# A change to a kernel

A Trainium2 kernel in raw Bass. Each change is traced through the code before it is run; then its result is given, and at the end why.

## The reference

~~~python
import numpy as np
import jax
import jax.numpy as jnp
def _softmax(x, axis=-1):
    return jax.nn.softmax(x, axis=axis)
def _gelu(x):
    return jax.nn.gelu(x, approximate=True)
def _silu(x):
    return jax.nn.silu(x)
def _sigmoid(x):
    return jax.nn.sigmoid(x)
def _layernorm(x, axis=-1, eps=1e-05):
    m = jnp.mean(x, axis=axis, keepdims=True)
    v = jnp.var(x, axis=axis, keepdims=True)
    return (x - m) / jnp.sqrt(v + eps)
def _scatter_add(tgt, idx, src, axis=0):
    return tgt.at[idx].add(src)
def _segment_sum(src, seg, n):
    return jax.ops.segment_sum(src, seg, n)
kernel_name = 'mk_adj_preln_d1_adj_r2_a7ce50'
def setup_inputs(seed: int=0):
    np.random.seed(seed)
    _w = jnp.asarray
    def _rec_inputs():
        import jax
        import jax.numpy as jnp
        _gk = jax.random.key(seed)
        x = -0.0005207 + 1.001 * jax.random.normal(jax.random.fold_in(_gk, 1), (8192, 128), jnp.float32)
        _w = (1.0 + jnp.arange(8192, dtype=jnp.float32)) ** (-0.5)
        _w = _w / _w.mean()
        _pij = jnp.clip(0.000488281 * _w[:, None] * _w[None, :], 0.0, 1.0)
        _a = jax.random.uniform(jax.random.fold_in(_gk, 2), (8192, 8192)) < _pij
        _a = jnp.logical_or(_a, jnp.eye(8192, dtype=bool))
        _af = _a.astype(jnp.float32)
        _af = _af * jax.random.uniform(jax.random.fold_in(_gk, 3), (8192, 8192), jnp.float32, 0.05, 1)
        adj = _af
        return (x, adj)
    x, adj = _rec_inputs()
    def _L0_gnn_setup():
        import jax, jax.numpy as jnp
        import numpy as np
        N = 4096
        D_IN = 128
        D_OUT = 128
        key = jax.random.key(seed)
        k1, k2, k3 = jax.random.split(key, 3)
        x = jax.random.normal(k1, (N, D_IN), dtype=jnp.float32)
        adj = jax.random.uniform(k2, (N, N), dtype=jnp.float32)
        W = jax.random.normal(k3, (D_OUT, D_IN), dtype=jnp.float32) * (1.0 / np.sqrt(D_IN))
        return {'x': x, 'adj': adj, 'W': W}
    _L0_gnn_all = _L0_gnn_setup()
    _L0_gnn_in = {k: v for k, v in _L0_gnn_all.items() if k in ('W',)}
    del _L0_gnn_all
    return {'x': x, 'adj': adj, 'L0_gnn_W': _L0_gnn_in['W']}
def reference(x, adj, L0_gnn_W):
    import jax
    import jax.numpy as jnp
    def _L0_gnn_ref(x, adj, W):
        import jax, jax.numpy as jnp
        import numpy as np
        N = 4096
        D_IN = 128
        D_OUT = 128
        A_hat = adj + jnp.eye(adj.shape[0], dtype=adj.dtype)
        d_inv_sqrt = jnp.sum(A_hat, axis=1) ** (-0.5)
        A_norm = d_inv_sqrt[:, None] * A_hat * d_inv_sqrt[None, :]
        support = x @ W.T
        out = A_norm @ support
        return jax.nn.relu(out)
    h = jnp.maximum(_layernorm(x, axis=-1), 0.0)
    x = x + _L0_gnn_ref(h, adj, L0_gnn_W)
    return x
_drawn_inputs = setup_inputs
def setup_inputs(seed=0):
    import zlib
    import numpy as np
    out = dict(_drawn_inputs(seed))
    spreads = {}
    factors = {}
    for name, (base, spread) in spreads.items():
        noise = np.random.default_rng([zlib.crc32(name.encode()), seed]).standard_normal(out[name].shape)
        drawn = base * np.exp(spread * noise) if base else spread * noise
        out[name] = jnp.asarray(drawn.astype(out[name].dtype))
    for name, factor in factors.items():
        out[name] = (out[name] * factor).astype(out[name].dtype)
    return out
~~~

## The kernel

This version passes the check below.

~~~python
import concourse.bass as bass
from concourse import mybir
from contextlib import ExitStack
F32 = mybir.dt.float32
BF16 = mybir.dt.bfloat16
ALU = mybir.AluOpType
ACT = mybir.ActivationFunctionType
AXX = mybir.AxisListType.X
P = 128
Q = 32
NQ = P // Q
SUB = 4
B = P * SUB
M = B // Q
RUN = 4
BAND = 3
RAW = 5
POOL = 14
NACC = 6
EARLY = False
BACKLOG = 20
HELP = 3
US_PER_MB = {1: 4.2, 2: 3.5, 3: 3.2, 4: 3.0}
US_LAND = 2.0
US_BLOCK = 3.45
US_FOLD, US_MIX, US_DEGREE, US_SCALE = 0.9, 0.9, 0.4, 2.4
US_FETCH_LAG = 1.0
class Run:
    def __init__(self, strip, first, width, kept, summed):
        self.strip, self.first, self.width, self.kept, self.summed = strip, first, width, kept, summed
        self.columns = range(first, first + width)
        self.homes = None
        self.number = None
class Plan:
    def __init__(self, G):
        self.G = G
        last_kept = [min(g + BAND, G - 1) for g in range(G)]
        lower, band, far, again = [], [], [], []
        for g in range(G):
            split = g // RUN * RUN
            lower.append([Run(g, a, RUN, True, True) for a in range(0, split, RUN)])
            band.append([Run(g, a, min(RUN, last_kept[g] + 1 - a), True, True)
                         for a in range(split, last_kept[g] + 1, RUN)])
            beyond = range(last_kept[g] + 1, G, RUN)
            far.append([Run(g, a, min(RUN, G - a), False, True) for a in beyond])
            again.append([Run(g, a, min(RUN, G - a), True, False) for a in beyond])
        self.near_runs = [len(lower[g]) + len(band[g]) for g in range(G)]
        self.far_runs = [len(far[g]) for g in range(G)]
        for g in range(G):
            for k, r in enumerate(lower[g] + band[g]):
                r.number = k
            for k, r in enumerate(far[g]):
                r.number = k
        self.has_again = [bool(again[g]) for g in range(G)]
        again = [r for g in range(G) for r in again[g]]
        rows_left = [G] * G
        sums_left = [NQ * (len(lower[g]) + len(band[g]) + len(far[g])) for g in range(G)]
        self.loads = []
        self.blocks = []
        self.sessions = []
        events = []
        ready = [None] * G
        raw_busy = [None] * RAW
        raw_free_at = [0.0] * RAW
        pool_owner = [None] * POOL
        flight, to_turn, to_sum, waiting, units, later = [], [], [], [], [], []
        act_jobs, dve_jobs, pe_jobs = [], [], []
        holder = {}
        bank_free = [(0.0, b, None) for b in range(NACC)]
        parked = set()
        t, step = 10.0, 0.1
        dma = t
        act = dve = pe = 0.0
        run, part, g = None, 0, 0
        started = -1
        finish_at = fetched_at = 0.0
        def put(at, *what):
            events.append((at, len(events), what))
        def known(r):
            return all(ready[b] is not None for b in r.columns)
        def done(n, what, at):
            later.append((at, "raw", (n, what)))
            i = self.loads[n][0].strip
            if what == "sum":
                sums_left[i] -= 1
                if not sums_left[i]:
                    dve_jobs.append((at, US_FOLD, "fold", i))
        def end_session(i, at):
            s = holder.pop(i)
            s["end"] = len(self.blocks) - 1
            if not rows_left[i]:
                s["how"] = "gather"
                dve_jobs.append((at, 0.7, "gather", s["no"]))
            elif i in parked:
                s["how"] = "merge"
                dve_jobs.append((at, 0.7, "merge", s["no"]))
            else:
                s["how"] = "park"
                parked.add(i)
                act_jobs.append((at, 0.6, "park", s["no"]))
        def pick(jobs):
            for k, job in enumerate(jobs):
                if job[0] <= t:
                    return jobs.pop(k)
            return None
        while len(self.blocks) < G * G or dve_jobs or act_jobs or pe_jobs or holder:
            t += step
            assert t < 4000
            for x in [x for x in later if x[0] <= t]:
                later.remove(x)
                if x[1] == "home":
                    pool_owner[x[2]] = None
                else:
                    n, what = x[2]
                    raw_busy[n % RAW].discard(what)
                    if not raw_busy[n % RAW]:
                        raw_busy[n % RAW] = None
                        raw_free_at[n % RAW] = t
            for x in [x for x in flight if x[0] <= t]:
                flight.remove(x)
                n = x[1]
                if self.loads[n][0].kept:
                    to_turn.append(n)
                    if self.loads[n][0].strip in self.loads[n][0].columns:
                        put(t, "eye", n)
                if self.loads[n][0].summed:
                    to_sum.append([n, SUB])
            if dma <= t and raw_busy[len(self.loads) % RAW] is None:
                if run is None:
                    while g < G and not (lower[g] or band[g] or far[g]):
                        g += 1
                    if g < G and g > started:
                        started = g
                        put(t, "x", g)
                        dve_jobs.append((t + 12, 2.2, "normalise", g))
                        dma += 1.2
                    near = {id(r): r for r in [self.loads[n][0] for n in to_turn] + [self.loads[x[1]][0] for x in flight]
                            if r.kept and known(r)}
                    backlog = SUB * (len(units) + sum(r.width for r in near.values()))
                    free = [(lower[h], r) for h in range(g, G if EARLY else min(g + 1, G)) for r in lower[h] if known(r)]
                    if EARLY or g == G:
                        free += [(again, r) for r in again if known(r)]
                    chosen = None
                    if free and (backlog < BACKLOG or g == G or not (far[g] or band[g])):
                        chosen = free[0]
                    elif g < G and far[g]:
                        chosen = (far[g], far[g][0])
                    elif g < G and band[g]:
                        chosen = (band[g], band[g][0])
                    if chosen:
                        chosen[0].remove(chosen[1])
                        run, part = chosen[1], 0
                if run is not None:
                    n = len(self.loads)
                    fetched_at = max(fetched_at, raw_free_at[n % RAW] + US_FETCH_LAG, dma - 5.0)
                    put(fetched_at, "fetch", n)
                    dma = max(dma, t - step) + US_PER_MB[run.width] * run.width / 4
                    raw_busy[n % RAW] = {k for k, on in (("turn", run.kept), ("sum", run.summed)) if on}
                    self.loads.append((run, part))
                    flight.append((dma + US_LAND, n))
                    part += 1
                    if part == NQ:
                        run = None
            if dve <= t:
                job = pick(dve_jobs)
                n = to_turn[0] if to_turn else None
                r = self.loads[n][0] if to_turn else None
                if r is not None and r.homes is None:
                    spare = [k for k in range(POOL) if pool_owner[k] is None]
                    if len(spare) >= r.width:
                        fits = [k for k in spare if all(k + c in spare for c in range(r.width))]
                        r.homes = [fits[0] + c for c in range(r.width)] if fits else spare[:r.width]
                        for k in r.homes:
                            pool_owner[k] = r
                if job:
                    _, took, what, arg = job
                    put(t, what, arg)
                    dve = max(dve, t - step) + took
                    if what == "fold":
                        pe_jobs.append((dve + 0.2, US_MIX, "mix", arg))
                    elif what == "degree":
                        put(dve + 0.2, "scale", arg)
                        ready[arg] = dve + US_SCALE + 0.2
                    elif what == "normalise":
                        put(dve, "spread", arg)
                        act_jobs.append((dve + 1.5, 2.0, "hidden", arg))
                    else:
                        s = self.sessions[arg]
                        bank_free.append((dve, s["bank"], s))
                        if what == "gather":
                            pe_jobs.append((max(dve + 0.2, finish_at), 2.2, "project", s["row"]))
                            finish_at = max(dve + 0.2, finish_at) + 5.0
                elif r is not None and r.homes is not None:
                    put(t, "turn", n)
                    dve = max(dve, t - step) + 0.17 + r.width * B / 960
                    to_turn.pop(0)
                    done(n, "turn", dve)
                    if self.loads[n][1] == NQ - 1:
                        waiting += [(r, c, dve) for c in r.columns]
                elif len(to_sum) > HELP:
                    n = to_sum.pop(1)[0]
                    put(t, "sum", n, None)
                    dve = max(dve, t - step) + 0.14 + self.loads[n][0].width * B / 960
                    done(n, "sum", dve)
            if act <= t:
                job = pick(act_jobs)
                if job:
                    _, took, what, arg = job
                    put(t, what, arg)
                    act = max(act, t - step) + took
                    if what == "park":
                        s = self.sessions[arg]
                        bank_free.append((act, s["bank"], s))
                    elif what == "finish":
                        put(act, "add", arg)
                        put(act + 4.0, "store", arg)
                elif to_sum:
                    x = to_sum[0]
                    n = x[0]
                    put(t, "sum", n, SUB - x[1])
                    act = max(act, t - step) + 0.22 + self.loads[n][0].width * P / 1200
                    x[1] -= 1
                    if not x[1]:
                        to_sum.pop(0)
                        done(n, "sum", act)
            units += [x for x in waiting if ready[x[1]] is not None and max(ready[x[1]], x[2]) <= t]
            waiting = [x for x in waiting if ready[x[1]] is None or max(ready[x[1]], x[2]) > t]
            if pe <= t:
                job = pick(pe_jobs)
                open_bank = [b for b in bank_free if b[0] <= t]
                able = [x for x in units if x[0].strip in holder] if not open_bank else units
                if job:
                    _, took, what, arg = job
                    put(t, what, arg)
                    pe = max(pe, t - step) + took
                    if what == "mix":
                        dve_jobs.append((pe + 0.2, US_DEGREE, "degree", arg))
                    else:
                        put(pe - 5.0, "again_x", arg)
                        act_jobs.append((pe + 0.2, 1.9, "finish", arg))
                elif able:
                    x = able[0]
                    units.remove(x)
                    r, c = x[:2]
                    i = r.strip
                    if i not in holder:
                        open_bank.sort(key=lambda b: b[0])
                        bank_free.remove(open_bank[0])
                        s = dict(no=len(self.sessions), row=i, bank=open_bank[0][1], former=open_bank[0][2],
                                 begin=len(self.blocks))
                        self.sessions.append(s)
                        holder[i] = s
                    s = holder[i]
                    put(t, "block", len(self.blocks))
                    home = r.homes[c - r.first]
                    self.blocks.append((r, c, s, home))
                    pe = max(pe, t - step) + US_BLOCK
                    later.append((pe, "home", home))
                    rows_left[i] -= 1
                    if not rows_left[i]:
                        end_session(i, pe + 0.2)
            for i in list(holder):
                idle = not any(x[0].strip == i for x in units)
                soon = any(x[0].strip == i for x in waiting)
                if len(holder) == NACC and idle and not soon and not any(b[0] <= t + 4 for b in bank_free):
                    end_session(i, max(t, pe) + 0.2)
                elif idle and not soon and rows_left[i] and self.done_with(i, g, again, rows_left[i]):
                    end_session(i, max(t, pe) + 0.2)
        self.timeline = [what for _, _, what in sorted(events)]
        self.us = t
    def done_with(self, i, g, again, left):
        return not EARLY and left == sum(r.width for r in again if r.strip == i) and g < self.G
def gcn_kernel(nc, x, adj, w, out):
    N, D = x.shape
    G = N // B
    EPS = 1e-5
    plan = Plan(G)
    loads, blocks, timeline = plan.loads, plan.blocks, plan.timeline
    assert Q * SUB == P == D and G * B == N and NQ == SUB
    x_v = x.rearrange("(q g t c) d -> g q c t d", q=NQ, t=SUB, c=Q)
    out_v = out.rearrange("(q g t c) d -> g q c t d", q=NQ, t=SUB, c=Q)
    adj_v = adj.rearrange("(a g u r) (q e) -> g a q r u e", a=NQ, g=G, u=SUB, r=Q, q=NQ)
    ctx = ExitStack()
    with ctx:
        def sb(name, shape, dt=F32):
            return ctx.enter_context(nc.sbuf_tensor(name, shape, dt))
        def pb(name):
            return ctx.enter_context(nc.psum_tensor(name, [P, B], F32))
        def sem(name):
            return ctx.enter_context(nc.semaphore(name))
        KEEP = G if EARLY else 2
        parks = [e[1] for e in timeline if e[0] == "park"]
        merges = [e[1] for e in timeline if e[0] == "merge"]
        gathers = [e[1] for e in timeline if e[0] == "gather"]
        row_of = [s["row"] for s in plan.sessions]
        parked_rows = [row_of[k] for k in parks]
        raw = [sb(f"raw{k}", [P, SUB * RUN * P]) for k in range(RAW)]
        pool_t = sb("pool", [P, POOL * SUB, M, Q])
        S = sb("S", [P, G, SUB, D])
        parked = sb("parked", [P, len(parked_rows), B])
        near_sums = sb("near_sums", [P, KEEP, max(plan.near_runs), M])
        far_sums = sb("far_sums", [P, KEEP, NQ * max(plan.far_runs), SUB])
        near_sum = sb("near_sum", [P, M])
        far_sum = sb("far_sum", [P, SUB])
        same_row = sb("same_row", [P, Q])
        degree = sb("degree", [P, G, SUB])
        factor = sb("factor", [P, G, SUB])
        minus_half = sb("minus_half", [P, SUB])
        ident = sb("ident", [P, P])
        w_rows = sb("w_rows", [P, D])
        wT = sb("wT", [P, P])
        xg = sb("xg", [P, SUB, D])
        total = sb("total", [P, B])
        x_out = (xg, sb("x_out", [P, SUB, D]))
        fin = sb("fin", [P, SUB, D])
        stats = sb("stats", [P, SUB, 6])
        moments = sb("moments", [P, SUB, 2])
        variance = sb("variance", [P, SUB])
        minus_mean = sb("minus_mean", [P, SUB])
        rstd = sb("rstd", [P, SUB])
        shift = sb("shift", [P, SUB])
        junk = sb("junk", [P, 2, RUN * P], BF16)
        acc = [pb(f"acc{r}") for r in range(NACC)]
        aux = pb("aux")
        fold = pb("fold")
        raw_in = [sem(f"raw_in{k}") for k in range(RAW)]
        w_in = sem("w_in")
        x_in = sem("x_in")
        x_out_in = [sem(f"x_out_in{r}") for r in range(2)]
        stored = [sem(f"stored{r}") for r in range(2)]
        ident_ready = sem("ident_ready")
        consts_ready = sem("consts_ready")
        wT_made = sem("wT_made")
        wT_ready = sem("wT_ready")
        eye_added = sem("eye_added")
        turned = sem("turned")
        multiplied = sem("multiplied")
        act_summed = sem("act_summed")
        dve_summed = sem("dve_summed")
        parked_ready = sem("parked_ready")
        merged_ready = sem("merged_ready")
        stats_ready = sem("stats_ready")
        moments_ready = sem("moments_ready")
        var_ready = sem("var_ready")
        rstd_ready = sem("rstd_ready")
        shift_ready = sem("shift_ready")
        h_ready = sem("h_ready")
        same_row_ready = sem("same_row_ready")
        near_sum_ready = sem("near_sum_ready")
        folded = sem("folded")
        degree_ready = sem("degree_ready")
        factor_ready = sem("factor_ready")
        s_ready = sem("s_ready")
        total_ready = sem("total_ready")
        projected = sem("projected")
        relu_ready = sem("relu_ready")
        fin_ready = sem("fin_ready")
        act_no, dve_no, turn_no, eye_no = {}, {}, {}, {}
        act_sums, dve_sums = 0, 0
        home_free = {}
        emptied = {}
        for e in timeline:
            if e[0] == "sum" and e[2] is None:
                dve_sums += 1
                dve_no[e[1]] = dve_sums
            elif e[0] == "sum":
                act_sums += 1
                act_no[e[1]] = act_sums
            elif e[0] == "turn":
                turn_no[e[1]] = len(turn_no) + 1
                run = loads[e[1]][0]
                if run not in home_free:
                    home_free[run] = max(emptied.get(k, 0) for k in run.homes)
            elif e[0] == "eye":
                eye_no[e[1]] = len(eye_no) + 1
            elif e[0] == "block":
                emptied[blocks[e[1]][3]] = e[1] + 1
        all_turned = {}
        for n, k in turn_no.items():
            all_turned[loads[n][0]] = max(k, all_turned.get(loads[n][0], 0))
        def raw_there(eng, n):
            eng.wait_ge(raw_in[n % RAW], 16 * NQ * (n // RAW + 1))
            if n in eye_no:
                eng.wait_ge(eye_added, eye_no[n])
        def raw_free(eng, n):
            m = n - RAW
            if m in act_no:
                eng.wait_ge(act_summed, act_no[m])
            if m in dve_no:
                eng.wait_ge(dve_summed, dve_no[m])
            if m in turn_no:
                eng.wait_ge(turned, turn_no[m])
        def load_quadrants(eng, n, quadrants):
            run, part = loads[n]
            first, past = run.first * P, (run.first + run.width) * P
            for q in quadrants:
                a, c = (part, q) if run.kept else (q, part)
                to = raw[n % RAW][Q * q:Q * (q + 1), 0:SUB * run.width * P].rearrange("r (u e) -> r u e", u=SUB)
                eng.dma_start(to, adj_v[run.strip, a, c][:, :, first:past]).then_inc(raw_in[n % RAW], 16)
        def rows_of(n):
            return raw[n % RAW][:, 0:SUB * loads[n][0].width * P].rearrange("p (u e) -> p u e", u=SUB)
        def by_node(rows):
            return rows.rearrange("f (q t c) -> f q t c", q=NQ, t=SUB)
        def nodes_in(eng, to, g, signal, quadrants):
            for q in quadrants:
                eng.dma_start(to[Q * q:Q * (q + 1)], x_v[g, q]).then_inc(signal, 16)
        def parked_there(eng, k):
            row = row_of[k]
            eng.wait_ge(parked_ready, parked_rows.index(row) + 1)
            earlier = [m for m in merges if row_of[m] == row and m < k]
            if earlier:
                eng.wait_ge(merged_ready, merges.index(earlier[-1]) + 1)
        block = ctx.enter_context(nc.Block())
        @block.sync
        def _(sp):
            sp.dma_start(w_rows[:], w[:, :]).then_inc(w_in, 16)
            fins = stores = 0
            for e in timeline:
                if e[0] == "fetch":
                    raw_free(sp, e[1])
                    load_quadrants(sp, e[1], (0, 1))
                elif e[0] == "x":
                    if e[1] >= 1:
                        sp.wait_ge(h_ready, e[1])
                    nodes_in(sp, xg, e[1], x_in, (0, 1))
                elif e[0] == "again_x":
                    if fins == 0:
                        sp.wait_ge(h_ready, G)
                    if fins >= 2:
                        sp.wait_ge(stored[fins % 2], 16 * NQ * (fins // 2))
                    nodes_in(sp, x_out[fins % 2], e[1], x_out_in[fins % 2], range(NQ))
                    fins += 1
                elif e[0] == "store":
                    sp.wait_ge(fin_ready, stores + 1)
                    for q in range(NQ):
                        sp.dma_start(out_v[e[1], q], x_out[stores % 2][Q * q:Q * (q + 1)]).then_inc(
                            stored[stores % 2], 16)
                    stores += 1
            for r in range(2):
                sp.wait_ge(stored[r], 16 * NQ * ((G + 1 - r) // 2))
        @block.gpsimd
        def _(pool):
            nc.gpsimd.memset(ident[:], 0.0).then_inc(consts_ready, 1)
            pool.wait_ge(consts_ready, 1)
            nc.gpsimd.affine_select(out=ident[:], in_=ident[:], compare_op=ALU.not_equal, fill=1.0, base=0,
                                    pattern=[[-1, P]], channel_multiplier=1).then_inc(ident_ready, 1)
            nc.gpsimd.memset(minus_half[:], -0.5).then_inc(consts_ready, 1)
            pool.wait_ge(ident_ready, 1)
            pool.wait_ge(consts_ready, 2)
            fins = 0
            for e in timeline:
                if e[0] == "eye":
                    n = e[1]
                    run, a = loads[n]
                    pool.wait_ge(raw_in[n % RAW], 16 * NQ * (n // RAW + 1))
                    width = run.width * P
                    at = (run.strip - run.first) * P
                    for u in range(SUB):
                        tile = raw[n % RAW][:, u * width + at + Q * u:u * width + at + Q * (u + 1)]
                        last = nc.gpsimd.tensor_tensor(out=tile, in0=tile, in1=ident[:, Q * a:Q * (a + 1)],
                                                       op=ALU.add)
                    last.then_inc(eye_added, 1)
                elif e[0] == "spread":
                    g = e[1]
                    pool.wait_ge(var_ready, g + 1)
                    if g >= 1:
                        pool.wait_ge(h_ready, g)
                    nc.gpsimd.tensor_tensor(out=rstd[:], in0=variance[:], in1=minus_half[:],
                                            op=ALU.pow).then_inc(rstd_ready, 1)
                    pool.wait_ge(rstd_ready, g + 1)
                    nc.gpsimd.tensor_tensor(out=shift[:], in0=minus_mean[:], in1=rstd[:],
                                            op=ALU.mult).then_inc(shift_ready, 1)
                elif e[0] == "scale":
                    g = e[1]
                    pool.wait_ge(degree_ready, g + 1)
                    nc.gpsimd.tensor_tensor(out=factor[:, g, :], in0=degree[:, g, :], in1=minus_half[:],
                                            op=ALU.pow).then_inc(factor_ready, 1)
                    pool.wait_ge(factor_ready, g + 1)
                    pool.wait_ge(h_ready, g + 1)
                    nc.gpsimd.tensor_tensor(out=S[:, g], in0=S[:, g],
                                            in1=factor[:, g, :].unsqueeze(2).broadcast_to([P, SUB, D]),
                                            op=ALU.mult).then_inc(s_ready, 1)
                elif e[0] == "add":
                    pool.wait_ge(relu_ready, fins + 1)
                    pool.wait_ge(x_out_in[fins % 2], 16 * NQ * (fins // 2 + 1))
                    nc.gpsimd.tensor_tensor(out=x_out[fins % 2][:], in0=fin[:], in1=x_out[fins % 2][:],
                                            op=ALU.add).then_inc(fin_ready, 1)
                    fins += 1
        @block.scalar
        def _(act):
            act.wait_ge(wT_made, 1)
            nc.scalar.copy(wT[:], aux[:, 0:P]).then_inc(wT_ready, 1)
            sums = fins = 0
            for e in timeline:
                if e[0] == "fetch":
                    raw_free(act, e[1])
                    load_quadrants(act, e[1], (2, 3))
                elif e[0] == "x":
                    if e[1] >= 1:
                        act.wait_ge(h_ready, e[1])
                    nodes_in(act, xg, e[1], x_in, (2, 3))
                elif e[0] == "sum" and e[2] is not None:
                    n, u = e[1:]
                    run, part = loads[n]
                    raw_there(act, n)
                    if run.strip >= KEEP:
                        act.wait_ge(degree_ready, run.strip - KEEP + 1)
                    sums += 1
                    if sums > 2:
                        act.wait_ge(act_summed, sums - 2)
                    if run.kept:
                        to = near_sums[:, run.strip % KEEP, run.number, SUB * part + u:SUB * part + u + 1]
                    else:
                        to = far_sums[:, run.strip % KEEP, NQ * run.number + part, u:u + 1]
                    nc.scalar.activation(junk[:, sums % 2, 0:run.width * P], rows_of(n)[:, u], ACT.Copy,
                                         accum_out=to).then_inc(act_summed, 1)
                elif e[0] == "park":
                    s = plan.sessions[e[1]]
                    act.wait_ge(multiplied, s["end"] + 1)
                    nc.scalar.copy(parked[:, parked_rows.index(s["row"]), :],
                                   acc[s["bank"]][:]).then_inc(parked_ready, 1)
                elif e[0] == "hidden":
                    g = e[1]
                    act.wait_ge(shift_ready, g + 1)
                    for s in range(SUB):
                        last = nc.scalar.activation(S[:, g, s, :], xg[:, s, :], ACT.Relu, bias=shift[:, s:s + 1],
                                                    scale=rstd[:, s:s + 1])
                    last.then_inc(h_ready, 1)
                elif e[0] == "finish":
                    i = e[1]
                    act.wait_ge(projected, fins + 1)
                    if fins >= 1:
                        act.wait_ge(fin_ready, fins)
                    for s in range(SUB):
                        last = nc.scalar.activation(fin[:, s, :], aux[:, s * D:(s + 1) * D], ACT.Relu,
                                                    scale=factor[:, i, s:s + 1])
                    last.then_inc(relu_ready, 1)
                    fins += 1
        @block.vector
        def _(dve):
            dve.wait_ge(ident_ready, 1)
            nc.vector.tensor_reduce(same_row[:], ident[:].rearrange("p (q c) -> p c q", q=NQ), AXX,
                                    ALU.add).then_inc(same_row_ready, 1)
            fins = 0
            for e in timeline:
                if e[0] == "turn":
                    n = e[1]
                    run, a = loads[n]
                    raw_there(dve, n)
                    if home_free[run]:
                        dve.wait_ge(multiplied, home_free[run])
                    k = 0
                    while k < run.width:
                        past = k + 1
                        while past < run.width and run.homes[past] == run.homes[past - 1] + 1:
                            past += 1
                        of = rows_of(n)[:, :, k * P:past * P].rearrange("p u (t c) -> p t u c", c=Q)
                        to = pool_t[:, SUB * run.homes[k]:SUB * (run.homes[past - 1] + 1), SUB * a:SUB * (a + 1), :]
                        last = nc.vector.transpose(to, of)
                        k = past
                    last.then_inc(turned, 1)
                elif e[0] == "sum" and e[2] is None:
                    n = e[1]
                    run, part = loads[n]
                    raw_there(dve, n)
                    if run.kept:
                        to = near_sums[:, run.strip % KEEP, run.number, SUB * part:SUB * (part + 1)]
                    else:
                        to = far_sums[:, run.strip % KEEP, NQ * run.number + part, :]
                    nc.vector.tensor_reduce(to, rows_of(n), AXX, ALU.add).then_inc(dve_summed, 1)
                elif e[0] == "normalise":
                    g = e[1]
                    dve.wait_ge(x_in, 16 * NQ * (g + 1))
                    if g >= 1:
                        dve.wait_ge(h_ready, g)
                    for s in range(SUB):
                        last = nc.vector.bn_stats(stats[:, s, :], xg[:, s, :])
                    last.then_inc(stats_ready, 1)
                    dve.wait_ge(stats_ready, g + 1)
                    for s in range(SUB):
                        last = nc.vector.bn_aggr(moments[:, s, :], stats[:, s, :])
                    last.then_inc(moments_ready, 1)
                    dve.wait_ge(moments_ready, g + 1)
                    nc.vector.tensor_scalar(minus_mean[:], moments[:, :, 0], -1.0, None, ALU.mult)
                    nc.vector.tensor_scalar(variance[:], moments[:, :, 1], EPS, None, ALU.add).then_inc(var_ready, 1)
                elif e[0] == "fold":
                    g = e[1]
                    mine = [n for n in range(len(loads)) if loads[n][0].strip == g and loads[n][0].summed]
                    dve.wait_ge(act_summed, max(act_no.get(n, 0) for n in mine))
                    if any(n in dve_no for n in mine):
                        dve.wait_ge(dve_summed, max(dve_no.get(n, 0) for n in mine))
                    if g >= 1:
                        dve.wait_ge(folded, g)
                    if plan.far_runs[g]:
                        nc.vector.tensor_reduce(far_sum[:], far_sums[:, g % KEEP, 0:NQ * plan.far_runs[g], :].rearrange(
                            "p k u -> p u k"), AXX, ALU.add)
                    nc.vector.tensor_reduce(near_sum[:], near_sums[:, g % KEEP, 0:plan.near_runs[g], :].rearrange(
                        "p k m -> p m k"), AXX, ALU.add).then_inc(near_sum_ready, 1)
                elif e[0] == "degree":
                    g = e[1]
                    dve.wait_ge(folded, g + 1)
                    if plan.far_runs[g]:
                        nc.vector.tensor_tensor(out=degree[:, g, :], in0=fold[:, 0:SUB], in1=far_sum[:],
                                                op=ALU.add).then_inc(degree_ready, 1)
                    else:
                        nc.vector.tensor_copy(degree[:, g, :], fold[:, 0:SUB]).then_inc(degree_ready, 1)
                elif e[0] == "merge":
                    s = plan.sessions[e[1]]
                    dve.wait_ge(multiplied, s["end"] + 1)
                    parked_there(dve, e[1])
                    home = parked[:, parked_rows.index(s["row"]), :]
                    nc.vector.tensor_tensor(out=home, in0=acc[s["bank"]][:], in1=home,
                                            op=ALU.add).then_inc(merged_ready, 1)
                elif e[0] == "gather":
                    s = plan.sessions[e[1]]
                    nodes = total[:].rearrange("f (t q c) -> f q t c", q=NQ, t=SUB)
                    if fins >= 1:
                        dve.wait_ge(projected, fins)
                    dve.wait_ge(multiplied, s["end"] + 1)
                    if s["row"] in parked_rows:
                        parked_there(dve, e[1])
                        nc.vector.tensor_tensor(out=nodes, in0=by_node(acc[s["bank"]][:]),
                                                in1=by_node(parked[:, parked_rows.index(s["row"]), :]),
                                                op=ALU.add).then_inc(total_ready, 1)
                    else:
                        nc.vector.tensor_copy(nodes, by_node(acc[s["bank"]][:])).then_inc(total_ready, 1)
                    fins += 1
        @block.tensor
        def _(pe):
            pe.wait_ge(w_in, 16)
            pe.wait_ge(ident_ready, 1)
            nc.tensor.transpose(aux[:, 0:P], w_rows[:], ident[:]).then_inc(wT_made, 1)
            fins = 0
            for e in timeline:
                if e[0] == "block":
                    k = e[1]
                    run, j, s, home = blocks[k]
                    if k == s["begin"] and s["former"]:
                        former = s["former"]
                        if former["how"] == "park":
                            pe.wait_ge(parked_ready, parks.index(former["no"]) + 1)
                        elif former["how"] == "merge":
                            pe.wait_ge(merged_ready, merges.index(former["no"]) + 1)
                        else:
                            pe.wait_ge(total_ready, gathers.index(former["no"]) + 1)
                    pe.wait_ge(s_ready, j + 1)
                    pe.wait_ge(turned, all_turned[run])
                    for t in range(SUB):
                        last = nc.tensor.matmul(acc[s["bank"]][:], S[:, j, t, :],
                                                pool_t[:, SUB * home + t].rearrange("p m r -> p (m r)"),
                                                start=k == s["begin"] and t == 0, stop=k == s["end"] and t == SUB - 1)
                    last.then_inc(multiplied, 1)
                elif e[0] == "mix":
                    g = e[1]
                    pe.wait_ge(near_sum_ready, g + 1)
                    pe.wait_ge(same_row_ready, 1)
                    for q in range(NQ):
                        last = nc.tensor.matmul(fold[Q * q:Q * (q + 1), 0:SUB], same_row[:],
                                                near_sum[:, SUB * q:SUB * (q + 1)], start=True, stop=True)
                    last.then_inc(folded, 1)
                elif e[0] == "project":
                    pe.wait_ge(total_ready, fins + 1)
                    if fins == 0:
                        pe.wait_ge(wT_ready, 1)
                    else:
                        pe.wait_ge(relu_ready, fins)
                    for s in range(SUB):
                        last = nc.tensor.matmul(aux[:, s * D:(s + 1) * D], total[:, s * P:(s + 1) * P], wT[:],
                                                start=True, stop=True)
                    last.then_inc(projected, 1)
                    fins += 1
def kernel(x, adj, L0_gnn_W):
    import numpy as np
    import concourse.bacc as bacc
    from concourse.bass_utils import run_bass_kernel_spmd
    nc = bacc.Bacc("TRN2", target_bir_lowering=False, num_devices=1, dynamic_dma_scratch_size=1024)
    arrays = {"x": np.ascontiguousarray(x), "adj": np.ascontiguousarray(adj), "w": np.ascontiguousarray(L0_gnn_W)}
    aps = [nc.dram_tensor(n, a.shape, mybir.dt.from_np(a.dtype), kind="ExternalInput").ap() for n, a in arrays.items()]
    out = nc.dram_tensor("out", arrays["x"].shape, F32, kind="ExternalOutput").ap()
    gcn_kernel(nc, *aps, out)
    return run_bass_kernel_spmd(nc, [arrays], core_ids=[0]).results[0]["out"]
~~~

## The check

Each version is built for the chip and then run in the instruction-level simulator with its race detector on. The run must end, and the outputs must be finite and agree with the reference within bounds. A version can fail by a data race, a semaphore race, a deadlock, NaN or inf, wrong values, a read of memory that it has not written, or a refusal by the build. The simulator fills memory that was never written with NaN and refuses most reads of bytes that still belong to an earlier tile. The race detector takes semaphore waits and drains, with what follows from them, as order. Queue order serves between TensorE's matmuls and transposes, except in the row-tile case below; on another engine it does not order a compute instruction's write after an earlier compute instruction's read, whatever the distance. It also counts as data races, when nothing orders them, two engines on one PSUM bank and 32-partition quadrant, reads included; two matmuls from different row tiles of one tiling mode into one bank and quadrant; and two Pool instructions in which different Q7 cores both read or both write the same 16 partitions, the cores being counted from each operand's start partition. A wait on an engine's compute instruction covers its earlier compute instructions. Most reads of SBUF or PSUM bytes last written under another tensor's name are refused, padding included.

## Change 1, to the kernel above

~~~diff
--- before.py
+++ after.py
@@ -20,11 +20,11 @@
 EARLY = False
 BACKLOG = 20
 HELP = 3
-US_PER_MB = {1: 4.2, 2: 3.5, 3: 3.2, 4: 3.0}
-US_LAND = 2.0
+US_PER_MB = {1: 4.9, 2: 3.9, 3: 3.5, 4: 3.3}
+US_LAND = 2.5
 US_BLOCK = 3.45
 US_FOLD, US_MIX, US_DEGREE, US_SCALE = 0.9, 0.9, 0.4, 2.4
-US_FETCH_LAG = 1.0
+US_MIX_LAG = 4.0
 class Run:
     def __init__(self, strip, first, width, kept, summed):
         self.strip, self.first, self.width, self.kept, self.summed = strip, first, width, kept, summed
@@ -87,7 +87,6 @@
                     dve_jobs.append((at, US_FOLD, "fold", i))
         def end_session(i, at):
             s = holder.pop(i)
-            s["end"] = len(self.blocks) - 1
             if not rows_left[i]:
                 s["how"] = "gather"
                 dve_jobs.append((at, 0.7, "gather", s["no"]))
@@ -152,7 +151,7 @@
                         run, part = chosen[1], 0
                 if run is not None:
                     n = len(self.loads)
-                    fetched_at = max(fetched_at, raw_free_at[n % RAW] + US_FETCH_LAG, dma - 5.0)
+                    fetched_at = max(fetched_at, raw_free_at[n % RAW])
                     put(fetched_at, "fetch", n)
                     dma = max(dma, t - step) + US_PER_MB[run.width] * run.width / 4
                     raw_busy[n % RAW] = {k for k, on in (("turn", run.kept), ("sum", run.summed)) if on}
@@ -177,7 +176,7 @@
                     put(t, what, arg)
                     dve = max(dve, t - step) + took
                     if what == "fold":
-                        pe_jobs.append((dve + 0.2, US_MIX, "mix", arg))
+                        pe_jobs.append((dve + US_MIX_LAG, US_MIX, "mix", arg))
                     elif what == "degree":
                         put(dve + 0.2, "scale", arg)
                         ready[arg] = dve + US_SCALE + 0.2
@@ -251,6 +250,7 @@
                         self.sessions.append(s)
                         holder[i] = s
                     s = holder[i]
+                    s["end"] = len(self.blocks)
                     put(t, "block", len(self.blocks))
                     home = r.homes[c - r.first]
                     self.blocks.append((r, c, s, home))
~~~

### Trace

1. Hunks in order.
   - `US_PER_MB`, `US_LAND`: modelled load and landing times grow. `US_FETCH_LAG` goes and `US_MIX_LAG = 4.0` comes.
   - `end_session`: no longer sets `s["end"]`.
   - `fetched_at`: loses the lag and `dma - 5.0`, so "fetch" events sort earlier on SP and Act.
   - "mix" moves from `dve + 0.2` to `dve + 4.0`.
   - `s["end"] = len(self.blocks)` is set before each block is appended.
   - No shape, tensor, bank or semaphore is added.

2. Is `s["end"]` off by one? `self.blocks.append` follows it, so block k gives `s["end"] = k`. A session opened at block 0 has begin 0 and end 0. A later block of that session, say 7, moves it to 7. `end_session` is reached only for strips in `holder`, each with at least one block, so the key exists. Readers wait `multiplied >= end + 1`, and PE increments once per block in index order.

3. Can park now read too early? An idle session formerly took the index of the newest block of any strip; now it takes its own last block. That last block is the final writer of its bank, and the Trainium skill's TensorE page says matmuls complete in program order. The `stop` flag also falls on the session's real last matmul. Bank reuse still waits on `parked_ready`, `merged_ready` or `total_ready` of `former`.

4. Can an earlier fetch overwrite a live raw slot? `raw_free` waits on `act_summed`, `dve_summed` and `turned` for load n - 5. Loads 0 to 4 have m < 0 and need none. Slot 0's second load waits for load 0's readers. Its semaphore target is 64 * (n // 5 + 1), and the next 64 start only after readers that waited for the previous 64. Data and counts hold.

5. Can an earlier fetch deadlock Act or SP? Load n is planned only when `raw_busy` is None, and `raw_free_at` is the tick that retired the last reader, later than that reader's put time. So fetch n sorts after every sum and turn of n - 5, for n = 5 as for the last. Its landing, eye, turn and sum sort after it, since `fetched_at <= t`.

6. Does the mix lag upset the sums' double buffer? Fold of strip g - 2 is followed by mix 4 us later and degree about 5 us later. Strip g starts a whole strip later: 64 loads of 1 MiB at 3.3 us each 4-wide run part, over 50 us even in part. So `degree` of g - 2, with its wait on `folded`, precedes strip g's sums on DVE, and `degree_ready` covers Act. PE's mix still waits on `near_sum_ready`. `ready` moves too, so blocks sort after their scale.

7. Can the planner run past `t < 4000`? About 256 MiB plus some 78 MiB of second reads at 3.3 us gives about 1,100 us. Fourteen homes hold the ten or so blocks waiting for columns plus one run.

8. Timing also orders the tail on SP: `again_x` number f waits for store f - 2, on the same queue. With project start p, store sorts at about p + 2.2 + 0.2 + 1.9 + 4.0 = p + 8.3, and again_x at p - 2.8. So p(f) - p(f-2) must exceed about 11.1. `finish_at` alone guarantees 10 between slots.
   - Rows 9, 10, 11 at the end: loads of row 10 and row 11 take 2 * 3.9 + 4.9 = 12.7 us, against 11.2 before. This widens.
   - Rows 12, 13, 14 become complete together at `ready[15]`. Blocks run 0 to 3.45, to 6.9; project 12 can start at 6.9; block 14 runs 9.1 to 12.55, project 13 to 14.75. If the third slot is later than 14.75, block (15, 15) runs to 18.2 and the gap is 11.3, which fits. If DVE took the first gather at once, the slot is 14.55 and the gap is 7.85: SP would then wait on its own later store.

9. Which branch occurs depends on whether DVE is inside a 2.3 us turn when the gather becomes ready. The changed load times and lag shift that phase, and the whole planner cannot be run by hand to fix it. Row 15 against row 13 has a similar thin margin. The modelled block, projection and finish times are unaltered.

10. Data, counts and bank ownership are sound. The riskiest altered access is park's read of an accumulator, closed by `act.wait_ge(multiplied, s["end"] + 1)`. The remaining risk is an SP deadlock in the tail, possible but not shown. The forecast is a pass, with deadlock the alternative.

Verdict before the run: it passes the check (chance of passing: 62 in 100).

### Result

The version deadlocked.

~~~text
DeadlockException: Deadlock detected!
simulate(): machine quiescent with 6 timeline(s) still parked — deadlock:
  Core 0: SP waits for an instruction of its own.
  Core 0: SP is stuck at I-1238 (DMACopy, kernel.py:406): stored1 (Sem110) is 0 and must be >= 64. SP I-1243 (DMACopy, kernel.py:436) would add 16, but comes 4 instructions after this wait, on the same engine; 31 more instructions would add to it.
  Core 0: PE is stuck at I-11576 (EventSemaphore, just before kernel.py:668): total_ready (Sem134) is 4 and must be >= 5. DVE I-9939 (TensorTensor, kernel.py:622) would add 1, but comes 29 instructions after I-9902, where DVE is stuck; 11 more instructions would add to it.
  Core 0: ACT is stuck at I-8231 (DMACopy, kernel.py:399): turned (Sem116) is 213 and must be >= 214. DVE I-9905 (StreamTranspose, kernel.py:559) would add 1, but comes 3 instructions after I-9902, where DVE is stuck; 78 more instructions would add to it.
  Core 0: DVE is stuck at I-9902 (EventSemaphore, just before kernel.py:559): raw_in4 (Sem104) is 3936 and must be >= 3968. SP I-1258 (DMACopy, kernel.py:399) would add 16, but comes 16 instructions after I-1238, where SP is stuck; 61 more instructions would add to it.
  Core 0: PL is stuck at I-2116 (TensorTensor, kernel.py:486): x_out_in1 (Sem108) is 64 and must be >= 128. SP I-1238 (DMACopy, kernel.py:406) would add 16, but SP is stuck at it; 27 more instructions would add to it.
~~~

## Trying a fix

Step 8 found this fault: SP's wait for stored1 >= 64 at I-1238 is again_x number 3, and store 1 begins 4 instructions behind it at I-1243. The repair must place each again_x after the store two projections earlier.

~~~diff
--- before.py
+++ after.py
@@ -75,4 +75,5 @@
         started = -1
         finish_at = fetched_at = 0.0
+        backs, stores = [], []
         def put(at, *what):
             events.append((at, len(events), what))
@@ -213,5 +214,6 @@
                     elif what == "finish":
                         put(act, "add", arg)
-                        put(act + 4.0, "store", arg)
+                        stores.append(act + 4.0)
+                        put(stores[-1], "store", arg)
                 elif to_sum:
                     x = to_sum[0]
@@ -236,5 +238,6 @@
                         dve_jobs.append((pe + 0.2, US_DEGREE, "degree", arg))
                     else:
-                        put(pe - 5.0, "again_x", arg)
+                        backs.append(max([pe - 5.0] + stores[:max(0, len(backs) - 1)]))
+                        put(backs[-1], "again_x", arg)
                         act_jobs.append((pe + 0.2, 1.9, "finish", arg))
                 elif able:
~~~

For number f, the list slice ends at store f - 2, and equal times sort by insertion, so that store now precedes again_x f. Slots 5 us apart, less one block of 3.45 us, leave about 6.5 us between p(f - 2) and p(f); again_x then still sorts before add f, and store f - 2 is already planned. The planner's durations stay the same, as do all semaphores and counts. The remaining risk is Act delay narrowing that margin, or another ordering fault hidden by this deadlock. Chance of passing: 88 in 100.

The patched version passed the check.

The pass confirms the patch, though the patched version was not run on a chip. It cures the fault by adding only the missing order, and keeps the whole change; the only again_x events it moves later are those that sorted ahead of the store they wait for, and none of these could have run where it stood. "The repair must place" is too strong: issuing that load from Act's queue would also avoid SP's self-wait. `stores[:max(0, len(backs) - 1)]` silently omits a store not yet planned, and no assertion guards that.

## Why change 1 failed

A wait on a queue cannot be met by an instruction behind it on the same queue. The planner's two sort times, `pe - 5.0` and `act + 4.0`, carried no such order. The kernel before the change had the same lines, and only its timing protected them. A chip would hang too: the Trainium skill's DMA page says a DMA's semaphore wait is held by the issuing sequencer before dispatch.

The trace in hindsight. Step 8's "the gap is 11.3, which fits" is not refuted: SP passed the third trip's wait and stopped at the fourth. But of rows 12 to 15, likely the rows in question, it worked only projection slots 0 and 2. Step 9 passed over slots 1 and 3 as "a similar thin margin". By step 8's own method that margin can be negative: in the same branch projection 13 starts at 12.55, projection 14 runs from 18.2 to 20.4, and projection 15 can start at 20.4 if its slot is due by then, a gap of 7.85. Step 10 then called the deadlock "possible but not shown" and forecast a pass, although no event dependence in the planner closed it and the change moved the load, landing and mix times feeding it. The patched version adds that dependence.

Step 6's "64 loads of 1 MiB" per strip is also wrong: strip 0 has 4 first-pass runs of 4 parts, 16 loads, about 53 us at 3.3 each; its conclusion stands. Steps 2 to 5 agree with the code and with the message, which names no data fault.

To carry over. When a change retunes the modelled times of a planner that sorts one queue's instructions, list each wait on that queue met only by another instruction of the same queue. Then check in the planned order that this instruction comes first, have the planner order the pair explicitly, or put the two on different queues without closing another cycle. A margin of tenths of a microsecond computed from earliest times does not close it.
